# A change to a kernel

A Trainium2 kernel in raw Bass. Each change is traced through the code before it is run; then its result is given, and at the end why.

## The inputs

From the reference program:

~~~python
kernel_name = 'mk_conv_preact_d4_conv_nhwc768_r4_ed9d26'
~~~

The reference program's inputs, by name, type and shape:

~~~text
x: float32 [2, 48, 48, 192]
L0_conv_registers: float32 [16, 192]
L0_conv_qkv_w: float32 [576, 192]
L0_conv_qkv_b: float32 [576]
L0_conv_out_w: float32 [192, 192]
L0_conv_out_b: float32 [192]
L1_conv_in_proj_w: float32 [192, 192]
L1_conv_conv_w: float32 [96, 1, 3, 3]
L1_conv_conv_b: float32 [96]
L1_conv_x_proj_w: float32 [4, 44, 96]
L1_conv_dt_projs_w: float32 [4, 96, 12]
L1_conv_dt_projs_b: float32 [4, 96]
L1_conv_A_logs: float32 [384, 16]
L1_conv_Ds: float32 [384]
L1_conv_out_norm_g: float32 [96]
L1_conv_out_norm_b: float32 [96]
L1_conv_out_proj_w: float32 [192, 96]
L2_conv_in_proj_w: float32 [192, 192]
L2_conv_conv_w: float32 [96, 1, 3, 3]
L2_conv_conv_b: float32 [96]
L2_conv_x_proj_w: float32 [4, 44, 96]
L2_conv_dt_projs_w: float32 [4, 96, 12]
L2_conv_dt_projs_b: float32 [4, 96]
L2_conv_A_logs: float32 [384, 16]
L2_conv_Ds: float32 [384]
L2_conv_out_norm_g: float32 [96]
L2_conv_out_norm_b: float32 [96]
L2_conv_out_proj_w: float32 [192, 96]
L3_conv_qkv_w: float32 [192, 576]
L3_conv_qkv_b: float32 [576]
L3_conv_proj_w: float32 [192, 192]
L3_conv_proj_b: float32 [192]
L3_conv_rel_pos_h: float32 [31, 16]
L3_conv_rel_pos_w: float32 [31, 16]
~~~

## The kernel

This version passes the check below. Parts that the changes do not touch are left out, as marked.

~~~python
from contextlib import ExitStack
import numpy as np
import concourse.bass as bass
from concourse import mybir
F32 = mybir.dt.float32
F16 = mybir.dt.float16
BF16 = mybir.dt.bfloat16
ALU = mybir.AluOpType
ACT = mybir.ActivationFunctionType
AX_X = mybir.AxisListType.X
B, H, W, C = 2, 48, 48, 192
L = H * W
TOK = B * L
CP, CC = 96, 2
# ... lines 15 to 19 left out
CH = 512
LCH = [(s, min(CH, L - s)) for s in range(0, L, CH)]
TCH = [(s, CH) for s in range(0, TOK, CH)]
NREG = 16
WIN = 7
PH, PW = 8, 16
NPH, NPW = H // PH, W // PW
NPT = NPH * NPW
KH, KW = PH + WIN - 1, PW + WIN - 1
CUTS = [(0, 5), (5, 5), (10, 4)]
WK = KH * KW
LK = L + NREG
DI, NS, DT_R, ND = 96, 16, 12, 4
QUARTER = HD ** -0.5
A_MOST, DT_LEAST = 2.0 ** 115, 2.0 ** -109
class Chain:
    def __init__(self, eng, sem, base=0):
        self.eng, self.sem, self.base, self.n = eng, sem, base, 0
    def __call__(self, ins):
        self.n += 1
        ins.then_inc(self.sem, 1)
        self.eng.wait_ge(self.sem, self.base + self.n)
# ... lines 42 to 51 left out
    def sb(self, name, shape, dtype=F32):
        return self.stack.enter_context(self.nc.sbuf_tensor(f"{self.name}_{name}", shape, dtype))
    def ps(self, name, shape, dtype=F32):
        return self.stack.enter_context(self.nc.psum_tensor(f"{self.name}_{name}", shape, dtype))
    def sem(self, name):
        self.sems.append(self.nc.alloc_semaphore(f"{self.name}_{name}"))
        return self.sems[-1]
    def block(self):
        return self.nc.Block()
def group_norm(nc, name, X, XN, group_mean, load=None):
# ... lines 62 to 72 left out
        loaded = s.sem("loaded")
        channel_ready, gm_ready, spread_ready, gv_ready = (
            s.sem(n) for n in ("channel", "gm", "spread", "gv"))
        var_ready, sd_ready, affine_ready, own = (s.sem(n) for n in ("var", "sd", "affine", "own"))
# ... lines 77 to 81 left out
                def _(sp):
                    load(sp, loaded)
# ... lines 84 to 116 left out
            def _(pe):
                pe.wait_ge(channel_ready, 1)
                pe.matmul(gm_ps[:, 0:CC * B], group_mean[:, :], mv[:, :, 0], start=True, stop=True)\
                  .then_inc(gm_ready, 1)
                pe.wait_ge(spread_ready, 1)
                pe.matmul(gv_ps[:, 0:CC * B], group_mean[:, :], spread[:], start=True, stop=True)\
                  .then_inc(gv_ready, 1)
            @block.scalar
            def _(act):
                act.wait_ge(var_ready, 1)
                act.activation(sd[:], sd[:], ACT.Sqrt).then_inc(sd_ready, 1)
                act.wait_ge(affine_ready, 1)
                for n, (c, b) in enumerate(parts):
                    if n % 2 == 0:
                        act.activation(XN[:, c, b * L:(b + 1) * L], X[:, c, b * L:(b + 1) * L],
                                       ACT.Identity, scale=rstd[:, n:n + 1], bias=shift[:, n:n + 1])\
                           .then_inc(xn_act, 1)
                act.wait_ge(xn_act, 2)
def out_projection(nc, name, X, OT, wT, bias_dram, rows, chunks):
    with Scope(nc, name) as s:
        w_sb = s.sb("w", [rows, chunks, C])
        b_sb = s.sb("b", [CP, CC])
        acc = [s.ps(f"acc{i}", [CP, CH]) for i in range(4)]
        loaded, ready, added = s.sem("loaded"), s.sem("ready"), s.sem("added")
        jobs = [(m, at, w) for m in range(CC) for at, w in TCH]
        with s.block() as block:
            @block.sync
            def _(sp):
                sp.dma_start(w_sb[:], wT.rearrange("(k p) n -> p k n", p=rows)).then_inc(loaded, 16)
                if bias_dram is not None:
                    with nc.allow_non_contiguous_dma(reason="a bias column"):
                        sp.dma_start(b_sb[:], bias_dram.rearrange("(c p) -> p c", p=CP)).then_inc(loaded, 16)
                sp.wait_ge(loaded, 32 if bias_dram is not None else 16)
            @block.tensor
            def _(pe):
                pe.wait_ge(loaded, 32 if bias_dram is not None else 16)
                for n, (m, at, w) in enumerate(jobs):
                    if n >= 4:
                        pe.wait_ge(added, n - 3)
                    for k in range(chunks):
                        mm = pe.matmul(acc[n % 4][:, 0:w], w_sb[:, k, m * CP:(m + 1) * CP],
                                       OT[:, k, at:at + w], start=k == 0, stop=k == chunks - 1)
                    mm.then_inc(ready, 1)
            @block.vector
            def _(dve):
                for n, (m, at, w) in enumerate(jobs):
                    dve.wait_ge(ready, n + 1)
                    x = X[:, m, at:at + w]
                    if bias_dram is not None:
                        dve.scalar_tensor_tensor(x, acc[n % 4][:, 0:w], b_sb[:, m:m + 1], x,
                                                 ALU.add, ALU.add).then_inc(added, 1)
                    else:
                        dve.tensor_tensor(x, acc[n % 4][:, 0:w], x, ALU.add).then_inc(added, 1)
                dve.wait_ge(added, len(jobs))
def qk_projection(nc, name, XN, wT, bias_dram, parts_dram, regs=None, q_keep=None, early=(),
                  patches=False):
# ... lines 173 to 175 left out
        w_sb = s.sb("w", [CP, CC, 2 * C])
# ... lines 177 to 181 left out
        acc = [s.ps(f"acc{i}", [CP, CH]) for i in range(4)]
        loaded, ready, valued, rounded, split = (
            s.sem(n) for n in ("loaded", "ready", "valued", "rounded", "split"))
# ... lines 185 to 187 left out
        jobs = []
# ... lines 189 to 214 left out
            def _(pe):
                pe.wait_ge(loaded, n_loads)
                for n, (slot, q, c, b, at, w, is_reg) in enumerate(jobs):
                    if n >= 4:
                        pe.wait_ge(valued, n - 3)
                    for k in range(CC):
                        rhs = r_sb[:, k, :] if is_reg else XN[:, k, b * L + at:b * L + at + w]
                        mm = pe.matmul(acc[n % 4][:, 0:w], w_sb[:, k, q * C + c * CP:q * C + (c + 1) * CP],
                                       rhs, start=k == 0, stop=k == CC - 1)
                    mm.then_inc(ready, 1)
# ... lines 225 to 258 left out
            def _(act):
                for n, (slot, q, c, b, at, w, _) in enumerate(jobs):
                    act.wait_ge(valued, n + 1)
                    if slot >= 2:
                        act.wait_ge(stored[slot % 2], 32 * (slot // 2))
                    act.activation(stored_order(n, hi[:, slot % 2, at:at + w]), home(n, value(n)), ACT.Copy)\
                       .then_inc(rounded, 1)
def v_projection(nc, name, XN, wT, bias_dram, V, regs=None):
    with Scope(nc, name) as s:
        w_sb = s.sb("w", [CP, CC, C])
        bias = s.sb("bias", [128, C])
        r_sb = s.sb("r", [CP, CC, NREG])
        acc = [s.ps(f"acc{i}", [128, CH]) for i in range(4)]
        loaded, ready, done = s.sem("loaded"), s.sem("ready"), s.sem("done")
        n_loads = 32 + (16 if regs is not None else 0)
        jobs = [(n, 128) for n in range(TOK // 128)] + ([(TOK // 128, NREG)] if regs is not None else [])
        with s.block() as block:
            @block.sync
            def _(sp):
                sp.dma_start(w_sb[:], wT.rearrange("(k p) n -> p k n", p=CP)[:, :, 2 * C:3 * C]).then_inc(loaded, 16)
                sp.dma_start(bias[:], bias_dram[2 * C:3 * C].rearrange("(a n) -> a n", a=1).to_broadcast([128, C]))\
                  .then_inc(loaded, 16)
                if regs is not None:
                    sp.dma_start(r_sb[:], regs.rearrange("(k p) n -> p k n", p=CP)).then_inc(loaded, 16)
                sp.wait_ge(loaded, n_loads)
            @block.tensor
            def _(pe):
                pe.wait_ge(loaded, n_loads)
                for n, (tile, rows) in enumerate(jobs):
                    if n >= 4:
                        pe.wait_ge(done, n - 3)
                    for k in range(CC):
                        src = XN[:, k, tile * 128:(tile + 1) * 128] if rows == 128 else r_sb[:, k, :]
                        mm = pe.matmul(acc[n % 4][0:rows, 0:C], src, w_sb[:, k, :], start=k == 0, stop=k == CC - 1)
                    mm.then_inc(ready, 1)
            @block.vector
            def _(dve):
                dve.wait_ge(loaded, n_loads)
                for n, (tile, rows) in enumerate(jobs):
                    dve.wait_ge(ready, n + 1)
                    dve.tensor_tensor(V[0:rows, tile, :, 0:HD], acc[n % 4][0:rows, 0:C].rearrange("p (h d) -> p h d", d=HD),
                                      bias[0:rows, :].rearrange("p (h d) -> p h d", d=HD), ALU.add)\
                       .then_inc(done, 1)
                dve.wait_ge(done, len(jobs))
# ... lines 303 to 308 left out
def image_of(ap):
    return ap.rearrange("p (h w) -> p h w", w=W)
def layer0_attention(nc, parts_dram, V, mask_d, eye_bf_d, eye, o_dram, sum_dram):
    HPB = 4
    UP = NPT
    U = 2 * UP
    NQ = U // 2
    QP = NQ // 2
    WKR = WK + NREG
    PQ = PH * PW
    VO = HD + 1
    ROWS = [n * KW + (NREG if k == len(CUTS) - 1 else 0) for k, (_, n) in enumerate(CUTS)]
# ... lines 321 to 323 left out
    with Scope(nc, "l0a") as s:
        Q = [s.sb(f"q{i}", [3 * HD, L], F16) for i in range(HPB)]
        K = [s.sb(f"k{i}", [3 * HD, LK], F16) for i in range(HPB)]
        VH = [s.sb(f"vh{i}", [110, NPT, len(CUTS), VO]) for i in range(HPB)]
# ... lines 328 to 330 left out
        P = s.sb("p", [PQ, 2, 2, WKR])
# ... lines 332 to 336 left out
        consts, ones_set, cleared = s.sem("consts"), s.sem("ones_set"), s.sem("cleared")
        loaded = [s.sem(f"loaded{i}") for i in range(HPB)]
        v_ready = [s.sem(f"v_ready{i}") for i in range(HPB)]
        stored = [s.sem(f"stored{i}") for i in range(2)]
        scored, maxed, exped, evac_dve, evac_act, summed, o_taken = (
            s.sem(n) for n in ("scored", "maxed", "exped", "evac_dve", "evac_act", "summed", "o_taken"))
        turned = [s.sem(f"turned{x}") for x in range(2)]
# ... lines 344 to 352 left out
        with s.block() as block:
# ... lines 354 to 398 left out
            def _(pe):
# ... lines 400 to 402 left out
                def scores(i, u):
# ... lines 404 to 407 left out
                    for x in range(2):
# ... lines 409 to 414 left out
                        mm = pe.matmul(out[:, x, WK:WKR], q, K[e][:, L:LK], start=False, stop=True)
                    mm.then_inc(scored, 1)
                def turn(i, u):
                    pe.wait_ge(exped, i * U + u + 1 + LEAD)
                    for x, evacuated in enumerate((evac_dve, evac_act)):
                        pe.wait_ge(evacuated, i * U + u + LEAD)
                        for c, (r0, _) in enumerate(CUTS):
                            mm = pe.transpose(t_ps[0:ROWS[c], x, c, :], P[:, u % 2, x, r0 * KW:r0 * KW + ROWS[c]],
                                              eye[0:PQ, 0:PQ])
                        mm.then_inc(turned[x], 1)
                def values(i, n):
# ... lines 426 to 428 left out
                    for c in range(len(CUTS)):
                        for g in range(4):
# ... lines 431 to 434 left out
                            mm = pe.matmul(o_ps[n % 2][32 * g:32 * g + VO, 0:PQ], VH[e][0:ROWS[c], p0 + x, c, :],
# ... lines 436 to 447 left out
            def _(dve):
# ... lines 449 to 451 left out
                for x in stored:
                    dve.sem_inc(x, 1)
                def top(i, u):
                    dve.wait_ge(scored, i * U + u + 1 + LEAD)
                    dve.wait_ge(exped, i * U + u + LEAD - 1)
                    dve.tensor_reduce(nmax[:, u % 2, :], s_ps[u % 2][:, :, 0:WKR], AX_X, ALU.max,
                                      negate=True).then_inc(maxed, 1)
                def take(i, u):
                    dve.wait_ge(turned[0], i * U + u + 1 + LEAD)
# ... lines 461 to 467 left out
                with dve.Fori(0, B * JB) as i:
                    for u in range(U + 2):
                        if u < U:
# ... lines 471 to 473 left out
                        if 1 <= u <= U:
                            take(i, u - 1)
            @block.scalar
            def _(act):
                lead(act, exped, evac_act)
                def exps(i, u):
                    act.wait_ge(maxed, i * U + u + 1 + LEAD)
                    for x in turned:
                        act.wait_ge(x, i * U + u + LEAD - 1)
                    for x in range(2):
                        last = act.activation(P[:, u % 2, x, :], s_ps[u % 2][:, x, 0:WKR], ACT.Exp,
                                              bias=nmax[:, u % 2, x:x + 1])
                    last.then_inc(exped, 1)
                def take(i, u):
                    act.wait_ge(turned[1], i * U + u + 1 + LEAD)
                    act.wait_ge(summed, i * NQ + u // 2 - 1 + LEAD)
                    evacuate(lambda o, p: act.activation(o, p, ACT.Copy), u, 1).then_inc(evac_act, 1)
                with act.Fori(0, B * JB) as i:
                    for u in range(U + 1):
                        if u < U:
# ... lines 494 to 517 stand in the diff
                sp.dma_start(w_sb[:], t[pre + "in_wT"].rearrange("(k p) n -> p k n", p=CP)).then_inc(loaded, 16)
                sp.dma_start(cw[:], t[pre + "conv_w"]).then_inc(loaded, 16)
                sp.dma_start(cb[:], t[pre + "conv_b"]).then_inc(loaded, 16)
                for n, (b, r) in enumerate(strips):
                    sp.wait_ge(z_moved, n + 1)
                    at = b * L + r * W
                    sp.dma_start(z_dram[:, at:at + STRIP], z[:, n % 2, :]).then_inc(z_stored[n % 2], 16)
                for x in z_stored:
                    sp.wait_ge(x, 16 * n_s // 2)
# ... lines 527 to 542 stand in the diff
            @block.scalar
# ... lines 544 to 560 stand in the diff
                       .then_inc(turned, 1)
                act.wait_ge(turned, B)
            @block.vector
# ... lines 564 to 583 stand in the diff
    LEAD = 4
    XR = 80
    with Scope(nc, name) as s:
        wx = s.sb("wx", [DI, ND, CP])
        wdt = s.sb("wdt", [DT_R, ND, DI])
        bdt = s.sb("bdt", [DI, ND])
        Dk = s.sb("dk", [DI, ND])
        dsum = s.sb("dsum", [DI, 1])
        skip = s.sb("skip", [DI, L])
        XD = s.sb("xd", [CP, 2, L])
        T = s.sb("t", [DI, 2, L])
        E = s.sb("e", [DI, 2, L])
        Wb = s.sb("wb", [DI, 2, L])
        parts = {k: s.sb(f"parts_{k}", [CP, 3, L], BF16) for k in ("x", "t", "u")}
        xd_ps = [s.ps(f"xd{i}", [CP, CH]) for i in range(4)]
        dt_ps = [s.ps(f"dt{i}", [DI, CH]) for i in range(4)]
        loaded = s.sem("loaded")
        xd_made, xd_taken, dt_made, dt_taken = (s.sem(n) for n in ("xd_made", "xd_taken", "dt_made", "dt_taken"))
        absed, exped, plus1, delta, logged, softed, dt_done, du_done, dt_held = (
            s.sem(n) for n in ("absed", "exped", "plus1", "delta", "logged", "softed", "dt_done", "du_done",
# ... lines 604 to 612 left out
        def lead(eng, *sems):
            for x in sems:
                eng.sem_inc(x, LEAD)
# ... lines 616 to 619 left out
        def source(k, b):
            return (UT if k % 2 else U)[:, bass.ds(b, 1), :]
        with s.block() as block:
            @block.sync
            def _(sp):
                sp.dma_start(wx[:], t[pre + "xwT"].rearrange("k p n -> p k n")).then_inc(loaded, 16)
                sp.dma_start(wdt[:], t[pre + "dtwT"].rearrange("k p n -> p k n")).then_inc(loaded, 16)
                sp.dma_start(bdt[:], t[pre + "dtb"]).then_inc(loaded, 16)
                sp.dma_start(Dk[:], t[pre + "D"]).then_inc(loaded, 16)
                with sp.Fori(0, B) as b:
# ... lines 630 to 632 left out
                    for k in range(ND):
# ... lines 634 to 639 left out
                        for w, d in (("u", du_dram), ("t", dt_dram)):
                            sp.wait_ge(low[w], n + 1 + LEAD)
                            for c in range(3):
                                for tl in range(3):
                                    dst = d[bass.ds(at, 1), :, c, :, tl, :].rearrange("a g c l -> (a g) c l")
# ... lines 645 to 669 left out
            def _(act):
# ... lines 671 to 674 left out
                def project(b, k):
# ... lines 676 to 793 left out
def ssm_scan(nc, name, t, pre, dt_dram, du_dram, bc_dram, y_dram):
    LEAD = 16
    NG, NT = 4, 3
# ... lines 797 to 801 left out
    with Scope(nc, name) as s:
        E4 = s.sb("e4", [128, 128], BF16)
        EN = s.sb("en", [3 * NS, 128], BF16)
        SUM = s.sb("sum", [128, NG, 32])
        A = s.sb("a", [128, ND * NG * NT])
        AO = s.sb("ao", [128, 2 * NG * NT])
        DT = s.sb("dt", [128, NT, L], BF16)
        DU = s.sb("du", [128, NT, L], BF16)
        BC = s.sb("bc", [3 * NS, 2, L], BF16)
        REP = [[s.sb(f"rep{d}{j}", [128, L]) for j in range(2)] for d in range(2)]
        dA = s.sb("da", [128, 2, L])
        S = s.sb("s", [128, NB, L])
# ... lines 814 to 816 left out
        consts = s.sem("consts")
        loaded = [s.sem(f"loaded{g}") for g in range(NG)]
# ... lines 819 to 847 left out
        with s.block() as block:
# ... lines 849 to 951 left out
            def _(act):
# ... lines 953 to 964 left out
                with act.Fori(0, B) as b:
                    with act.Fori(0, 2) as o:
# ... lines 967 to 971 left out
                        for r, (kind, d, n, c) in enumerate(uses):
# ... lines 973 to 975 left out
                            src = ring[r % 3][:, 0:w]
                            act.wait_ge(restored, i * R + r + 1 + R)
                            if kind == "bc":
                                if n == 0 and c == 0:
                                    act.wait_ge(weighted, i * UN + UN + (0 if d else NG * NT))
                                act.activation(REP[d][n][:, at:at + w], src, ACT.Copy).then_inc(act_took, 1)
# ... lines 982 to 996 left out
            def _(dve):
# ... lines 998 to 1000 left out
                dve.wait_ge(consts, 64)
                dve.tensor_scalar(A[:], A[:], 88.0, None, ALU.min).then_inc(a_capped, 1)
                dve.wait_ge(a_exped, 1)
                dve.tensor_scalar(A[:], A[:], A_MOST, -1.0, ALU.min, ALU.mult).then_inc(a_turned, 1)
                with dve.Fori(0, B * 2) as i:
                    for n in range(UN):
# ... lines 1007 to 1011 left out
                        for c, (at, w) in enumerate(CHK):
                            r = index["du", d, n, c]
                            dve.wait_ge(restored, i * R + r + 1 + R)
                            dve.tensor_tensor(S[:, n % NB, at:at + w], ring[r % 3][:, 0:w],
                                              REP[d][0][:, at:at + w], ALU.mult).then_inc(dve_took, 1)
                        a, v = taken_by(index["du", d, n, NK - 1])
                        dve.wait_ge(act_took, i * PER_A + a + LEAD)
                        dve.wait_ge(dve_took, i * PER_V + v + LEAD)
                        dve.tensor_tensor_scan(way(S[:, n % NB, :], d), way(dA[:, n % 2, :], d),
                                               way(S[:, n % NB, :], d), 0.0, ALU.mult, ALU.add)\
                           .then_inc(scanned, 1)
            @block.gpsimd
            def _(pool):
                lead(pool, weighted)
                with pool.Fori(0, B * 2) as i:
                    for n in range(UN):
                        d, _, _ = place(n)
# ... lines 1029 to 1128 stand in the diff
    with Scope(nc, name) as s:
        table = s.sb("table", [CP, 2, HPC // 2, 2 * H - 1, 2])
        hi = s.sb("hi", [CP, 2, B, L], F16)
        lo = s.sb("lo", [CP, 2, B, L], F16)
        acc = [s.ps(f"acc{i}", [CP, CH]) for i in range(4)]
        loaded, ready, rounded, split = (s.sem(n) for n in ("loaded", "ready", "rounded", "split"))
        stored = [s.sem(f"stored{i}") for i in range(2)]
        rows = [(kind, p) for kind in range(2) for p in range(HPC // 2)]
        NR = len(rows)
        STORES = 16 * 2 * B
        NGR = H // RG
        jobs = [(r, g) for r in range(NR) for g in range(NGR)]
        J = len(jobs)
        def lead(eng, *sems):
            for x in sems:
                eng.sem_inc(x, LEAD)
        def banked(n):
            return acc[n % 4][:, 0:RG * B * H].rearrange("p (x b k) -> p x b k", b=B, k=H)
        def home(n, buf):
            r, g = jobs[n]
            im = buf[:, r % 2, :, :].rearrange("p b (h w) -> p b h w", w=W)
# ... lines 1150 to 1152 left out
        with s.block() as block:
            @block.sync
            def _(sp):
                sp.dma_start(table[:], t["l3_rel"]).then_inc(loaded, 16)
                with sp.Fori(0, CC) as c:
                    for r, (kind, p) in enumerate(rows):
                        sp.wait_ge(split, c * J + (r + 1) * NGR + LEAD)
                        for b in range(B):
                            head = c * HPC + b * NH + 2 * p
                            for part, buf in enumerate((hi, lo)):
                                sp.dma_start(rel_dram[kind][part][bass.ds(head, 2), :, :].rearrange("e k l -> k e l"),
                                             buf[:, r % 2, b, :]).then_inc(stored[r % 2], 16)
# ... lines 1165 to 1167 left out
            def _(pe):
                pe.wait_ge(loaded, 16)
                lead(pe, ready)
                with pe.Fori(0, CC) as c:
                    for n, (r, g) in enumerate(jobs):
# ... lines 1173 to 1175 left out
                        for x in range(RG):
# ... lines 1177 to 1179 left out
                            mm = pe.matmul(acc[n % 4][:, x * B * H:(x + 1) * B * H], lhs, rhs, start=True, stop=True)
                        mm.then_inc(ready, 1)
            @block.scalar
            def _(act):
                lead(act, rounded)
                for x in stored:
                    act.sem_inc(x, 1)
                with act.Fori(0, CC) as c:
                    for n, (r, g) in enumerate(jobs):
                        act.wait_ge(ready, c * J + n + 1 + LEAD)
                        if g == 0:
                            act.wait_ge(stored[r % 2], c * (STORES * NR // 2) + r // 2 * STORES + 1)
                        act.activation(home(n, hi), banked(n), ACT.Copy).then_inc(rounded, 1)
            @block.vector
            def _(dve):
                lead(dve, split)
                with dve.Fori(0, CC) as c:
                    for n, (r, g) in enumerate(jobs):
                        dve.wait_ge(rounded, c * J + n + 1 + LEAD)
                        dve.tensor_tensor(home(n, lo), banked(n), home(n, hi), ALU.subtract).then_inc(split, 1)
def layer3_attention(nc, t, parts_dram, rel_dram, V, eye, o_dram, sum_dram):
# ... lines 1201 to 1214 left out
    with Scope(nc, "l3a") as s:
        QA = [s.sb(f"qa{i}", [128, L], F16) for i in range(2)]
        QB = [s.sb(f"qb{i}", [ROW_SHIFT + 1, L], F16) for i in range(2)]
        KA = [s.sb(f"ka{i}", [128, L], F16) for i in range(2)]
        KB = [s.sb(f"kb{i}", [ROW_SHIFT + 1, L], F16) for i in range(2)]
        VH = [s.sb(f"vh{i}", [128, KT, ONE]) for i in range(2)]
        P = s.sb("p", [128, 4, 2, CH])
# ... lines 1222 to 1231 left out
        consts, ones_set = s.sem("consts"), s.sem("ones_set")
        loaded = [s.sem(f"loaded{i}") for i in range(2)]
# ... lines 1234 to 1236 left out
        scored, exped, summed, o_taken, misc_made, misc_taken, mx_made, mx_taken, m_made, m16_made = (
            s.sem(n) for n in ("scored", "exped", "summed", "o_taken", "misc_made", "misc_taken", "mx_made",
                               "mx_taken", "m_made", "m16_made"))
# ... lines 1240 to 1392 left out
            def _(act):
                lead(act, exped)
                with act.Fori(0, BH // HPB) as i:
                    for g in range(ST):
                        w = LCH[g % SPH // PAIRS][1]
                        act.wait_ge(scored, i * ST + g + 1 + ST)
                        before = quad_of[g - 4] + 1 if g >= 4 else 0
                        act.wait_ge(summed, i * HPB * NQD + before + 2 * NQD)
                        act.activation(P[:, g % 4, :, 0:w], s_ps[g % 2][:, :, 0:w], ACT.Exp).then_inc(exped, 1)
# ... lines 1402 to 1459 left out
def load_output(nc, name, o_dram, sum_dram, inv_dram, OT, patches=False):
    with Scope(nc, name) as s:
# ... lines 1462 to 1468 left out
        loaded = [s.sem(f"loaded{i}") for i in range(len(rows))]
        spread = [s.sem(f"spread{i}") for i in range(len(rows))]
        flat = lambda d: d[:, :].rearrange("a l -> (a l)").rearrange("(p n) -> p n", p=128)
        with s.block() as block:
# ... lines 1473 to 1487 left out
            def _(dve):
                dve.wait_ge(sums_loaded, 16)
                dve.reciprocal(INV[:], SUMS[:]).then_inc(inverted, 1)
                for r, (c, b) in enumerate(rows):
                    dve.wait_ge(loaded[r], 16)
                    dve.wait_ge(spread[r], 16 * HPC)
                    strips = NPH if patches else 1
# ... lines 1495 to 1502 left out
def build(nc, t, out):
    with ExitStack() as outer:
# ... lines 1505 to 1508 left out
        eye = g.sb("eye", [128, 128])
        ones_mean = g.sb("ones_mean", [DI, DI])
# ... lines 1511 to 1518 left out
            sp.dma_start(eye[:], t["eye"]).then_inc(sem, 16)
            sp.dma_start(ones_mean[:], t["ones_mean"]).then_inc(sem, 16)
        load.total = 16 * (CC * B + 3)
        with Scope(nc, "l0") as s0:
# ... lines 1523 to 1529 left out
            def patch_loads():
                def transfer(dst, src):
                    return lambda sp: sp.dma_start(dst.rearrange("p h e -> p (h e)"), src).then_inc(v_loaded, 16)
                loads = []
                reg_at = CUTS[-1][1] * KW
                for b in range(B):
                    for p in range(NPT):
                        _, (kr, kc), _ = window_of(p)
                        for c, (r0, nr) in enumerate(CUTS):
                            src = v_dram[b * L:(b + 1) * L, :].rearrange("(h w) e -> h w e", w=W)
# ... lines 1540 to 1544 left out
            with Scope(nc, "l0n") as sn:
                XN = sn.sb("xn", [CP, CC, TOK])
                group_norm(nc, "gn0", X, XN, group_mean, load)
                with Scope(nc, "l0vt") as sv:
                    VT = sv.sb("vt", [128, TOK // 128 + 1, NH, HD])
                    v_projection(nc, "l0v", XN, t["l0_wT"], t["L0_conv_qkv_b"], VT, regs=t["l0_regsT"])
                    with nc.Block() as block:
                        @block.sync
                        def _(sp):
                            half = TOK // 256
                            for k in range(2):
                                sp.dma_start(
                                    v_dram[0:TOK, :].rearrange("(n p) e -> p n e", p=128)[:, k * half:(k + 1) * half, :],
                                    VT[:, k * half:(k + 1) * half, :, :].rearrange("p n h e -> p n (h e)"))\
                                  .then_inc(v_stored, 16)
                            sp.dma_start(v_dram[TOK:TOK + NREG, :],
                                         VT[0:NREG, TOK // 128, :, :].rearrange("p h e -> p (h e)")).then_inc(v_stored, 16)
                            sp.wait_ge(v_stored, 48)
                qk_projection(nc, "l0qk", XN, t["l0_wT"], t["L0_conv_qkv_b"], parts, regs=t["l0_regsT"],
# ... lines 1564 to 1566 left out
                def _(sp):
                    sp.wait_ge(v_loaded, 16 * B * NPT * (len(CUTS) + 1))
            layer0_attention(nc, parts, V, t["l0_mask"], t["eye_bf"], eye, o_dram, sum_dram)
        with Scope(nc, "l0o") as so:
            OT = so.sb("ot", [CP, CC, TOK])
            load_output(nc, "l0t", o_dram, sum_dram, inv_dram, OT, patches=True)
            out_projection(nc, "l0p", X, OT, t["l0_owT"], t["L0_conv_out_b"], CP, CC)
        for layer in (1, 2):
            pre = f"l{layer}_"
            z_dram = dram(pre + "z", [DI, TOK], F32)
            skip_dram = dram(pre + "skip", [B, DI, L], F32)
            dt_dram = dram(pre + "dtp", [B * ND, 4, 3, 8, 3, L], BF16)
            du_dram = dram(pre + "dup", [B * ND, 4, 3, 8, 3, L], BF16)
            bc_dram = dram(pre + "bcp", [B * ND * 2, 3, NS, L], BF16)
            y_dram = dram(pre + "y", [B * 2 + 1, DI, L], F32)
            with Scope(nc, pre + "u") as su:
                U = su.sb("u", [DI, B, L])
                UT = su.sb("ut", [DI, B, L])
# ... lines 1585 to 1596 stand in the diff
        o_dram = dram("l3_out", [B * C, L], F32)
        sum_dram = dram("l3_sums", [BH, L], F32)
        inv_dram = dram("l3_inverses", [BH, L], F32)
        with Scope(nc, "l3") as s3:
            V = s3.sb("v", [128, TOK // 128, NH, HD])
            with Scope(nc, "l3q") as sq:
                QF = sq.sb("qf", [CP, CC, TOK])
                with Scope(nc, "l3n") as sn:
                    XN = sn.sb("xn", [CP, CC, TOK])
                    group_norm(nc, "gn3", X, XN, group_mean)
                    v_projection(nc, "l3v", XN, t["l3_wT"], t["l3_b"], V)
                    qk_projection(nc, "l3qk", XN, t["l3_wT"], t["l3_b"], parts, q_keep=QF)
                rel_terms(nc, "l3r", QF, t, rel)
            layer3_attention(nc, t, parts, rel, V, eye, o_dram, sum_dram)
# ... lines 1611 to 1617 left out
            def _(sp):
                for c in range(CC):
                    sp.dma_start(out[c * CP:(c + 1) * CP, :], X[:, c, :]).then_inc(stored, 16)
                sp.wait_ge(stored, 16 * CC)
def shape_constants():
# ... lines 1623 to 1626 left out
    k["ones_mean"] = np.full((DI, DI), 1.0 / DI, np.float32)
# ... lines 1628 to 1656 left out
def kernel(**inputs):
# ... lines 1658 to 1660 left out
    turned = lambda m: np.ascontiguousarray(m.T)
# ... lines 1662 to 1702 left out
~~~

## The check

Each version is built for the chip and then run in the instruction-level simulator with its race detector on. The run must end, and the outputs must be finite and agree with the reference within bounds. A version can fail by a data race, a semaphore race, a deadlock, NaN or inf, wrong values, a read of memory that it has not written, or a refusal by the build. The simulator fills memory that was never written with NaN and refuses most reads of bytes that still belong to an earlier tile. The race detector takes semaphore waits and drains, with what follows from them, as order. Queue order serves between TensorE's matmuls and transposes, except in the row-tile case below; on another engine it does not order a compute instruction's write after an earlier compute instruction's read, whatever the distance. It also counts as data races, when nothing orders them, two engines on one PSUM bank and 32-partition quadrant, reads included; two matmuls from different row tiles of one tiling mode into one bank and quadrant; and two Pool instructions in which different Q7 cores both read or both write the same 16 partitions, the cores being counted from each operand's start partition. A wait on an engine's compute instruction covers its earlier compute instructions. Most reads of SBUF or PSUM bytes last written under another tensor's name are refused, padding included.

## Change 1, to the kernel above

~~~diff
--- before.py
+++ after.py
@@ -494,24 +494,37 @@
                             exps(i, u)
                         if u >= 1:
                             take(i, u - 1)
-def ssm_conv(nc, name, XN, t, pre, U, UT, z_dram):
+def ssm_conv(nc, name, XN, t, pre, U, UT, z_dram, eye):
     PADW = W + 2
     STRIP = PH * W
+    E_MOST = 3e38
     with Scope(nc, name) as s:
         w_sb = s.sb("w", [CP, CC, 2 * DI])
         cw = s.sb("cw", [DI, 9])
         cb = s.sb("cb", [DI, 1])
+        diag = s.sb("diag", [DI, 9, DI])
         pad = s.sb("pad", [DI, B, H + 2, PADW])
         z = s.sb("z", [DI, 2, STRIP])
         conv = s.sb("conv", [DI, B, L])
         e = s.sb("e", [DI, B, L])
-        acc = [s.ps(f"acc{i}", [DI, CH]) for i in range(4)]
-        loaded, padded, ready, placed, z_moved, z_stored0, z_stored1 = (
-            s.sem(n) for n in ("loaded", "padded", "ready", "placed", "z_moved", "z_stored0", "z_stored1"))
-        z_stored = (z_stored0, z_stored1)
-        convolved, own, exped, gated, turned = (s.sem(n) for n in ("convolved", "own", "exped", "gated", "turned"))
+        x_ps = [s.ps(f"x{i}", [DI, CH]) for i in range(3)]
+        z_ps = [s.ps(f"zp{i}", [DI, CH]) for i in range(3)]
+        c_ps = [s.ps(f"c{i}", [DI, CH]) for i in range(2)]
+        loaded, padded, x_ready, placed, z_ready, z_moved, diag_made, taps_summed = (
+            s.sem(n) for n in ("loaded", "padded", "x_ready", "placed", "z_ready", "z_moved", "diag_made",
+                               "taps_summed"))
+        z_stored = [s.sem(f"z_stored{i}") for i in range(2)]
+        tapped, own, strip_moved, exped, raised, logged, sigmoid, gated, turned = (
+            s.sem(n) for n in ("tapped", "own", "strip_moved", "exped", "raised", "logged", "sigmoid", "gated",
+                               "turned"))
         strips = [(b, r) for b in range(B) for r in range(0, H, PH)]
         n_s = len(strips)
+        PE_STRIPS = [(1, r) for r in range(2 * PH, H, PH)]
+        DVE_UNITS = [(0, 0), (0, 2 * PH), (0, 4 * PH), (1, 0)]
+        UNIT = 2 * PH
+        Z_PER = n_s // len(PE_STRIPS)
+        def placed_for(b, last_row):
+            return b * (H // PH) + min(last_row, H - 1) // PH + 1
         with s.block() as block:
             @block.sync
             def _(sp):
@@ -527,16 +540,31 @@
             @block.tensor
             def _(pe):
                 pe.wait_ge(loaded, 48)
-                for n, (b, r) in enumerate(strips):
-                    if n >= 2:
-                        pe.wait_ge(placed, n - 1)
-                        pe.wait_ge(z_moved, n - 1)
+                def project(n, half, out, done):
+                    b, r = strips[n]
                     at = b * L + r * W
-                    for half in range(2):
-                        for k in range(CC):
-                            mm = pe.matmul(acc[2 * (n % 2) + half][:, 0:STRIP], w_sb[:, k, half * DI:(half + 1) * DI],
-                                           XN[:, k, at:at + STRIP], start=k == 0, stop=k == CC - 1)
-                        mm.then_inc(ready, 1)
+                    for k in range(CC):
+                        mm = pe.matmul(out[:, 0:STRIP], w_sb[:, k, half * DI:(half + 1) * DI],
+                                       XN[:, k, at:at + STRIP], start=k == 0, stop=k == CC - 1)
+                    mm.then_inc(done, 1)
+                for n in range(n_s):
+                    if n >= 3:
+                        pe.wait_ge(placed, n - 2)
+                    project(n, 0, x_ps[n % 3], x_ready)
+                pe.wait_ge(diag_made, 1)
+                for j, (b, r) in enumerate(PE_STRIPS):
+                    for n in range(j * Z_PER, (j + 1) * Z_PER):
+                        if n >= 3:
+                            pe.wait_ge(z_moved, n - 2)
+                        project(n, 1, z_ps[n % 3], z_ready)
+                    pe.wait_ge(placed, placed_for(b, r + PH))
+                    if j >= 2:
+                        pe.wait_ge(strip_moved, j - 1)
+                    for k in range(9):
+                        mm = pe.matmul(c_ps[j % 2][:, 0:STRIP].rearrange("p (h w) -> p h w", w=W), diag[:, k, :],
+                                       pad[:, b, r + k // 3:r + k // 3 + PH, k % 3:k % 3 + W],
+                                       start=k == 0, stop=k == 8)
+                    mm.then_inc(taps_summed, 1)
             @block.gpsimd
             def _(pool):
                 pool.memset(pad[:], 0.0).then_inc(padded, 1)
@@ -544,17 +572,30 @@
             def _(act):
                 act.wait_ge(padded, 1)
                 for n, (b, r) in enumerate(strips):
-                    act.wait_ge(ready, 2 * n + 1)
+                    act.wait_ge(x_ready, n + 1)
                     act.activation(pad[:, b, 1 + r:1 + r + PH, 1:1 + W],
-                                   acc[2 * (n % 2)][:, 0:STRIP].rearrange("p (h w) -> p h w", w=W), ACT.Copy)\
+                                   x_ps[n % 3][:, 0:STRIP].rearrange("p (h w) -> p h w", w=W), ACT.Copy)\
                        .then_inc(placed, 1)
-                    act.wait_ge(ready, 2 * n + 2)
-                    if n >= 2:
-                        act.wait_ge(z_stored[n % 2], 16 * (n // 2))
-                    act.activation(z[:, n % 2, :], acc[2 * (n % 2) + 1][:, 0:STRIP], ACT.Copy).then_inc(z_moved, 1)
+                act.wait_ge(loaded, 48)
+                for j, (b, r) in enumerate(PE_STRIPS):
+                    for n in range(j * Z_PER, (j + 1) * Z_PER):
+                        act.wait_ge(z_ready, n + 1)
+                        if n >= 2:
+                            act.wait_ge(z_stored[n % 2], 16 * (n // 2))
+                        act.activation(z[:, n % 2, :], z_ps[n % 3][:, 0:STRIP], ACT.Copy).then_inc(z_moved, 1)
+                    act.wait_ge(taps_summed, j + 1)
+                    act.activation(conv[:, b, r * W:(r + PH) * W], c_ps[j % 2][:, 0:STRIP], ACT.Identity,
+                                   bias=cb[:, 0:1]).then_inc(strip_moved, 1)
                 for b in range(B):
-                    act.wait_ge(convolved, b + 1)
+                    act.wait_ge(tapped, 3 + b)
+                    act.wait_ge(strip_moved, len(PE_STRIPS) * b)
                     act.activation(e[:, b, :], conv[:, b, :], ACT.Exp, scale=-1.0).then_inc(exped, 1)
+                for b in range(B):
+                    act.wait_ge(raised, b + 1)
+                    act.activation(e[:, b, :], e[:, b, :], ACT.Ln).then_inc(logged, 1)
+                for b in range(B):
+                    act.wait_ge(logged, b + 1)
+                    act.activation(e[:, b, :], e[:, b, :], ACT.Exp, scale=-1.0).then_inc(sigmoid, 1)
                 for b in range(B):
                     act.wait_ge(gated, b + 1)
                     act.activation(image_of(UT[:, b, :]), U[:, b, :].rearrange("p (h w) -> p w h", w=W), ACT.Copy)\
@@ -564,20 +605,24 @@
             def _(dve):
                 link = Chain(dve, own)
                 dve.wait_ge(loaded, 48)
-                for b in range(B):
-                    dve.wait_ge(placed, n_s // B * (b + 1))
-                    c = image_of(conv[:, b, :])
+                for k in range(9):
+                    mk = dve.tensor_scalar(diag[:, k, :], eye[0:DI, 0:DI], cw[:, k:k + 1], None, ALU.mult)
+                mk.then_inc(diag_made, 1)
+                for b, r in DVE_UNITS:
+                    dve.wait_ge(placed, placed_for(b, r + UNIT))
+                    c = image_of(conv[:, b, :])[:, r:r + UNIT, :]
                     for k in range(9):
-                        src = pad[:, b, k // 3:k // 3 + H, k % 3:k % 3 + W]
+                        src = pad[:, b, r + k // 3:r + k // 3 + UNIT, k % 3:k % 3 + W]
                         if k == 0:
                             link(dve.tensor_scalar(c, src, cw[:, 0:1], cb[:, 0:1], ALU.mult, ALU.add))
                         else:
                             link(dve.scalar_tensor_tensor(c, src, cw[:, k:k + 1], c, ALU.mult, ALU.add))
-                    dve.sem_inc(convolved, 1)
+                    dve.sem_inc(tapped, 1)
                 for b in range(B):
                     dve.wait_ge(exped, b + 1)
-                    link(dve.tensor_scalar(e[:, b, :], e[:, b, :], 1.0, None, ALU.add))
-                    link(dve.reciprocal(e[:, b, :], e[:, b, :]))
+                    dve.tensor_scalar(e[:, b, :], e[:, b, :], 1.0, E_MOST, ALU.add, ALU.min).then_inc(raised, 1)
+                for b in range(B):
+                    dve.wait_ge(sigmoid, b + 1)
                     dve.tensor_tensor(U[:, b, :], conv[:, b, :], e[:, b, :], ALU.mult).then_inc(gated, 1)
                 dve.wait_ge(gated, B)
 def ssm_prepare(nc, name, t, pre, U, UT, dt_dram, du_dram, bc_dram, skip_dram):
@@ -1029,100 +1074,123 @@
                         pool.wait_ge(scanned, i * UN + n + 1 + LEAD)
                         pool.tensor_tensor(S[:, n % NB, :], S[:, n % NB, :], REP[d][1][:], ALU.mult)\
                             .then_inc(weighted, 1)
-def ssm_gate(nc, name, t, pre, ones_mean, y_dram, skip_dram, z_dram, YG):
+def ssm_gate(nc, name, t, pre, eye, ones_mean, y_dram, skip_dram, z_dram, YG):
+    STRIP = PH * W
+    E_MOST = 3e38
+    LAG = 2
     with Scope(nc, name) as s:
         y = s.sb("y", [DI, B, L])
         yt = s.sb("yt", [DI, B, L])
         sk = s.sb("sk", [DI, B, L])
         z = s.sb("z", [DI, B, L])
+        e = s.sb("e", [DI, B, L])
+        yc = s.sb("yc", [DI, B, L])
         g = s.sb("g", [DI, 1])
         bb = s.sb("b", [DI, 1])
+        eps = s.sb("eps", [DI, 1])
+        centre = s.sb("centre", [DI, DI])
         acc = [s.ps(f"acc{i}", [DI, CH]) for i in range(4)]
         var_ps = [s.ps(f"var{i}", [DI, CH]) for i in range(4)]
         loaded = [s.sem(f"loaded{b}") for b in range(B)]
-        consts, zlink = s.sem("consts"), s.sem("zlink")
-        joined, meaned, centred, squared, varied, eps_added, rooted, normed, scaled, zexp, zgate, done, own = (
-            s.sem(n) for n in ("joined", "meaned", "centred", "squared", "varied", "eps_added", "rooted",
-                               "normed", "scaled", "zexp", "zgate", "done", "own"))
-        jobs = [(b, at, w) for b in range(B) for at, w in LCH]
-        NJ = len(LCH)
+        z_loaded = [s.sem(f"z_loaded{b}") for b in range(B)]
+        consts, centre_made = s.sem("consts"), s.sem("centre_made")
+        centred, kept, squared, varied, logged, rooted, scaled, done = (
+            s.sem(n) for n in ("centred", "kept", "squared", "varied", "logged", "rooted", "scaled", "done"))
+        zexped, zraised, zlogged, zsigmoid, zgated = (
+            s.sem(n) for n in ("zexped", "zraised", "zlogged", "zsigmoid", "zgated"))
+        jobs = [(b, r * W) for b in range(B) for r in range(0, H, PH)]
+        NJ = len(jobs)
+        PER = NJ // B
+        def piece(buf, n):
+            b, at = jobs[n]
+            return buf[:, b, at:at + STRIP]
         with s.block() as block:
             @block.sync
             def _(sp):
-                for b in range(B):
-                    for dst, src in ((y, y_dram[2 * b + 1]), (yt, y_dram[2 * b + 2]), (sk, skip_dram[b]),
-                                     (z, z_dram[:, b * L:(b + 1) * L])):
-                        sp.dma_start(dst[:, b, :], src).then_inc(loaded[b], 16)
                 sp.dma_start(g[:], t[pre + "norm_g"]).then_inc(consts, 16)
                 sp.dma_start(bb[:], t[pre + "norm_b"]).then_inc(consts, 16)
-            @block.gpsimd
-            def _(pool):
                 for b in range(B):
-                    pool.wait_ge(loaded[b], 64)
-                    pool.tensor_tensor(y[:, b, :], y[:, b, :], sk[:, b, :], ALU.add).then_inc(own, 1)
+                    sp.dma_start(z[:, b, :], z_dram[:, b * L:(b + 1) * L]).then_inc(z_loaded[b], 16)
                 for b in range(B):
-                    pool.wait_ge(zexp, b + 1)
-                    pool.wait_ge(scaled, NJ * (b + 1))
-                    pool.wait_ge(zgate, b + 1)
-                    pool.tensor_tensor(YG[:, 0, b * L:(b + 1) * L], yt[:, b, :], z[:, b, :], ALU.mult).then_inc(done, 1)
-                pool.wait_ge(done, B)
+                    for dst, src in ((y, y_dram[2 * b + 1]), (yt, y_dram[2 * b + 2]), (sk, skip_dram[b])):
+                        sp.dma_start(dst[:, b, :], src).then_inc(loaded[b], 16)
             @block.tensor
             def _(pe):
-                for n, (b, at, w) in enumerate(jobs):
-                    pe.wait_ge(joined, b + 1)
-                    if n >= 4:
-                        pe.wait_ge(centred, n - 3)
-                    pe.matmul(acc[n % 4][:, 0:w], ones_mean[:], y[:, b, at:at + w], start=True, stop=True)\
-                      .then_inc(meaned, 1)
-                for n, (b, at, w) in enumerate(jobs):
+                pe.wait_ge(centre_made, 2)
+                def take_variance(n):
                     pe.wait_ge(squared, n + 1)
                     if n >= 4:
-                        pe.wait_ge(eps_added, n - 3)
-                    pe.matmul(var_ps[n % 4][:, 0:w], ones_mean[:], yt[:, b, at:at + w], start=True, stop=True)\
+                        pe.wait_ge(logged, n - 3)
+                    pe.matmul(var_ps[n % 4][:, 0:STRIP], ones_mean[:], piece(y, n), start=True, stop=True)\
                       .then_inc(varied, 1)
+                for n in range(NJ + LAG):
+                    if n < NJ:
+                        b, at = jobs[n]
+                        if n % PER == 0:
+                            pe.wait_ge(loaded[b], 48)
+                        if n >= 4:
+                            pe.wait_ge(kept, n - 3)
+                        turned = yt[:, b, :].rearrange("p (w h) -> p h w", h=H)[:, at // W:at // W + PH, :]
+                        out = acc[n % 4][:, 0:STRIP]
+                        pe.matmul(out, centre[:], piece(y, n), start=True, stop=False)
+                        pe.matmul(out, centre[:], piece(sk, n), start=False, stop=False)
+                        pe.matmul(out.rearrange("p (h w) -> p h w", w=W), centre[:], turned, start=False, stop=True)\
+                          .then_inc(centred, 1)
+                    if n >= LAG:
+                        take_variance(n - LAG)
             @block.scalar
             def _(act):
-                act.wait_ge(consts, 32)
                 for b in range(B):
-                    act.wait_ge(loaded[b], 64)
-                    act.wait_ge(own, b + 1)
-                    act.activation(sk[:, b, :], z[:, b, :], ACT.Exp, scale=-1.0).then_inc(zexp, 1)
-                for n, (b, at, w) in enumerate(jobs):
-                    act.wait_ge(centred, n + 1)
-                    act.activation(yt[:, b, at:at + w], y[:, b, at:at + w], ACT.Square).then_inc(squared, 1)
-                for n, (b, at, w) in enumerate(jobs):
-                    act.wait_ge(eps_added, n + 1)
-                    act.activation(yt[:, b, at:at + w], yt[:, b, at:at + w], ACT.Ln).then_inc(rooted, 1)
-                    act.wait_ge(rooted, 2 * n + 1)
-                    act.activation(yt[:, b, at:at + w], yt[:, b, at:at + w], ACT.Exp, scale=-0.5).then_inc(rooted, 1)
-                for n, (b, at, w) in enumerate(jobs):
-                    act.wait_ge(normed, n + 1)
-                    act.activation(yt[:, b, at:at + w], y[:, b, at:at + w], ACT.Identity, scale=g[:, 0:1],
-                                   bias=bb[:, 0:1]).then_inc(scaled, 1)
+                    act.wait_ge(z_loaded[b], 16)
+                    act.activation(e[:, b, :], z[:, b, :], ACT.Exp, scale=-1.0).then_inc(zexped, 1)
+                for b in range(B):
+                    act.wait_ge(zraised, b + 1)
+                    act.activation(e[:, b, :], e[:, b, :], ACT.Ln).then_inc(zlogged, 1)
+                act.wait_ge(centre_made, 2)
+                for n in range(NJ + LAG):
+                    if n < NJ:
+                        act.wait_ge(kept, n + 1)
+                        act.activation(piece(y, n), piece(yc, n), ACT.Square).then_inc(squared, 1)
+                    if n >= LAG:
+                        act.wait_ge(varied, n - LAG + 1)
+                        act.activation(piece(y, n - LAG), var_ps[(n - LAG) % 4][:, 0:STRIP], ACT.Ln, bias=eps[:, 0:1])\
+                           .then_inc(logged, 1)
+                for b in range(B):
+                    act.wait_ge(zlogged, b + 1)
+                    act.activation(e[:, b, :], e[:, b, :], ACT.Exp, scale=-1.0).then_inc(zsigmoid, 1)
+                for n in range(NJ):
+                    act.wait_ge(logged, n + 1)
+                    act.activation(piece(y, n), piece(y, n), ACT.Exp, scale=-0.5).then_inc(rooted, 1)
             @block.vector
             def _(dve):
+                def finish(n):
+                    b, at = jobs[n]
+                    dve.wait_ge(scaled, n + 1)
+                    dve.wait_ge(zgated, b + 1)
+                    dve.scalar_tensor_tensor(YG[:, 0, b * L + at:b * L + at + STRIP], piece(yc, n), bb[:, 0:1], piece(z, n),
+                                             ALU.add, ALU.mult).then_inc(done, 1)
+                dve.memset(eps[:], 1e-5).then_inc(centre_made, 1)
+                dve.tensor_tensor(centre[:], eye[0:DI, 0:DI], ones_mean[:], ALU.subtract).then_inc(centre_made, 1)
+                dve.wait_ge(consts, 32)
                 for b in range(B):
-                    dve.wait_ge(own, b + 1)
-                    dve.tensor_tensor(image_of(y[:, b, :]), image_of(y[:, b, :]),
-                                      yt[:, b, :].rearrange("p (w h) -> p h w", h=H), ALU.add).then_inc(joined, 1)
-                for n, (b, at, w) in enumerate(jobs):
-                    dve.wait_ge(meaned, n + 1)
-                    dve.tensor_tensor(y[:, b, at:at + w], y[:, b, at:at + w], acc[n % 4][:, 0:w], ALU.subtract)\
-                       .then_inc(centred, 1)
-                for b in range(B):
-                    dve.wait_ge(zexp, b + 1)
-                    link = Chain(dve, zlink, 2 * b)
-                    link(dve.tensor_scalar(sk[:, b, :], sk[:, b, :], 1.0, None, ALU.add))
-                    link(dve.reciprocal(sk[:, b, :], sk[:, b, :]))
-                    dve.tensor_tensor(z[:, b, :], z[:, b, :], sk[:, b, :], ALU.mult).then_inc(zgate, 1)
-                for n, (b, at, w) in enumerate(jobs):
-                    dve.wait_ge(varied, n + 1)
-                    dve.tensor_scalar(yt[:, b, at:at + w], var_ps[n % 4][:, 0:w], 1e-5, None, ALU.add)\
-                       .then_inc(eps_added, 1)
-                for n, (b, at, w) in enumerate(jobs):
-                    dve.wait_ge(rooted, 2 * n + 2)
-                    dve.tensor_tensor(y[:, b, at:at + w], y[:, b, at:at + w], yt[:, b, at:at + w], ALU.mult)\
-                       .then_inc(normed, 1)
+                    dve.wait_ge(zexped, b + 1)
+                    dve.tensor_scalar(e[:, b, :], e[:, b, :], 1.0, E_MOST, ALU.add, ALU.min).then_inc(zraised, 1)
+                for n in range(NJ):
+                    dve.wait_ge(centred, n + 1)
+                    dve.tensor_copy(piece(yc, n), acc[n % 4][:, 0:STRIP]).then_inc(kept, 1)
+                for n in range(NJ):
+                    b, _ = jobs[n]
+                    if n % PER == 0:
+                        dve.wait_ge(zsigmoid, b + 1)
+                        dve.tensor_tensor(z[:, b, :], z[:, b, :], e[:, b, :], ALU.mult).then_inc(zgated, 1)
+                    dve.wait_ge(rooted, n + 1)
+                    dve.wait_ge(kept, n + 1)
+                    dve.scalar_tensor_tensor(piece(yc, n), piece(yc, n), g[:, 0:1], piece(y, n), ALU.mult, ALU.mult)\
+                       .then_inc(scaled, 1)
+                    if n >= 1:
+                        finish(n - 1)
+                finish(NJ - 1)
+                dve.wait_ge(done, NJ)
 def rel_terms(nc, name, QF, t, rel_dram):
     RG = 4
     LEAD = 16
@@ -1585,12 +1653,12 @@
                 with Scope(nc, pre + "n") as sn:
                     XN = sn.sb("xn", [CP, CC, TOK])
                     group_norm(nc, f"gn{layer}", X, XN, group_mean)
-                    ssm_conv(nc, pre + "conv", XN, t, pre, U, UT, z_dram)
+                    ssm_conv(nc, pre + "conv", XN, t, pre, U, UT, z_dram, eye)
                 ssm_prepare(nc, pre + "prep", t, pre, U, UT, dt_dram, du_dram, bc_dram, skip_dram)
             ssm_scan(nc, pre + "scan", t, pre, dt_dram, du_dram, bc_dram, y_dram)
             with Scope(nc, pre + "o") as so:
                 YG = so.sb("yg", [DI, 1, TOK])
-                ssm_gate(nc, pre + "gate", t, pre, ones_mean, y_dram, skip_dram, z_dram, YG)
+                ssm_gate(nc, pre + "gate", t, pre, eye, ones_mean, y_dram, skip_dram, z_dram, YG)
                 out_projection(nc, pre + "proj", X, YG, t[pre + "owT"], None, DI, 1)
         parts = [[dram(f"l3_{w}{p}", [B * C, L], F16) for p in range(2)] for w in "qk"]
         rel = [[dram(f"l3_rel{k}{p}", [BH, H, L], F16) for p in range(2)] for k in range(2)]
~~~

### Trace

1. The hunks in order.
 - `ssm_conv`: new `eye` argument, `diag` [96,9,96], 3+3+2 PSUM tensors, new semaphores, and constants `PE_STRIPS`, `DVE_UNITS`, `UNIT`, `Z_PER`.
 - Its tensor block: x projections, then z projections mixed with 9-tap matmuls into `c_ps`.
 - Its scalar block: placement, z moves, strip evacuation, Exp, Ln, Exp.
 - Its vector block: `diag`, taps by units, min with `E_MOST`, gating.
 - `ssm_gate`: rewritten; the Pool block is gone, centring is a matmul, LAG is 2.
 - Two call sites pass `eye`.

2. Geometry. PH=8, W=48, so STRIP=384, inside CH=512 (one 2 KiB bank). n_s=12. `PE_STRIPS` = (1,16),(1,24),(1,32),(1,40), four strips; Z_PER=3. `DVE_UNITS` cover b=0 rows 0-47 and b=1 rows 0-15. Every row of `conv` is written once. PSUM: 3+3+2=8 banks in conv; in gate 4+4=8. Earlier kernel functions also scope their own PSUM; full but not over.

3. Placement. `placed_for(b, last_row)`: for (0,0) the taps read pad rows 0..17, image rows up to 16, strip index 2, so three placements: 0+16//8+1=3. For (0,16): row 32 gives 5. For (0,32): 48 clipped to 47 gives 6. For (1,0): 6+3=9. PE j=0: (1,16), last read pad row 16+2+7=25, image row 24, needs strip 3 of b=1: 6+24//8+1=10. j=3: 6+5+1=12. Later strips write disjoint rows of `pad`, so no overlap with running taps: unit (0,0) reads pad rows to 17; strip 2 writes pad rows 17-24, placed; strip 3 begins at 25. The borders come from the memset, which act waited for, and `placed` follows it.

4. x projections. `if n >= 3: pe.wait_ge(placed, n - 2)`: n=3 reuses x_ps[0] after placed 1, which is strip 0. n=11 waits 9, strip 8, same bank 2. z: n=3 waits z_moved 1, likewise. c_ps: j=2 waits strip_moved 1, j=3 waits 2. All closed.

5. Does the ordering deadlock? Once `loaded` is met, PE finishes x by act's placements alone, which need only `padded` and x_ready. Then `diag_made` needs DVE, which needs `loaded`. Loop j=0: z 0..2, taps_summed 1. Act j=0: z_ready 1..3; for n=2 z_stored[0]>=16 needs sp's store 0, which waits z_moved 1. Then taps_summed 1. PE j=1: n=3 waits z_moved 1. No cycle. The sp count `16 * n_s // 2`=96 equals six stores per slot.

6. z_stored with slots: act n=2 waits 16, n=4 waits 32 on slot 0; the next DMA on slot 0 is issued only after z_moved, so fills cannot mix. `z_stored` now a list of sems; the retained sp loop uses it identically.

7. `loaded` is shared by three DMAs, waited only at the total 48. Act reads `cb` after its own `act.wait_ge(loaded, 48)`. DVE reads `cw` and `cb` after 48. `eye` was loaded by the load function with total 16*(CC*B+3), before layer 0, where it is used by transposes; its completion is behind the earlier block.

8. `diag`: nine DVE writes, the ninth carries the increment; a wait on an engine's compute instruction covers its earlier compute instructions. The matmul: out[m,·]=sum_k diag[k,m]·pad[k,·]=cw[m]*pad[m]. Moving operand is [96,8,48] strided, 384 columns. Output rearranged to [96,8,48]. Accumulation k==0 start to k==8 stop, with z projections in other banks. Tap index k//3, k%3 matches the DVE form. Bias is added through Identity with `cb`.

9. `tapped`: `dve.sem_inc(tapped, 1)` after link's wait covers completion. Act: b=0 waits tapped 3, b=1 waits 4. Units 0-2 are b=0, unit 3 is b=1. `strip_moved` waits 0 and 4. `wait_ge(...,0)` is trivially met. For b=1, act reads its own `conv` writes after strip_moved 4. Each semaphore has one incrementing engine. Does unit 3 of conv writing b=1 rows 0-15 overlap act's strips at rows 16-47? Disjoint.

10. Link across units: each link waits base+n, so own increments in sequence. In the DVE end loop, `conv` by act for b=1 is read by DVE after `sigmoid` b+1, which act reaches after strip_moved 4. PE's reads of `pad` precede nothing that writes the rows they read.

11. Values: sigmoid = exp(-ln(1+exp(-x))). `tensor_scalar(..., 1.0, E_MOST, ALU.add, ALU.min)`: in plain arithmetic, leaving aside what the simulator refuses on the way, if exp overflowed to inf, min gives 3e38, below FLT_MAX 3.4e38, Ln about 88.7, Exp about 3e-39, subnormal or zero, finite. Does the inf turn up on the way? The previous form also let exp produce inf into `e`, and moderate drawn inputs do not reach -88. The Ln range on the chip has no limit that the Trainium skill states. `E_MOST` is a legal fp32 immediate.

12. WAR on `e`: act Exp writes e, DVE raises after exped, act Ln after raised, act Exp waits `logged` b+1 on itself, DVE reads after sigmoid. U write then `gated`, UT. `turned` >= B waits remain. The name `turned` in gate is a local AP, no clash.

13. Gate loads. y, yt, sk to loaded[b], 48; z to z_loaded[b], 16; g and bb to `consts`, 32. PE waits loaded[b] 48 at n=0 and n=6. The sp block has no closing wait, but every load is waited by another engine, and DVE's last `done` >= NJ ends behind them.

14. Centring. `centre` = I − ones/96; symmetric, so lhsT needs no transpose. Three matmuls accumulate y, sk and turned. `turned` = yt viewed "p (w h) -> p h w", rows at//W..+8: shape [96,8,48], inner step 48 elements; legal, merely slow. start=True only on the first; the rearranged output names the same 384 columns. fp32 matmul takes fp32 operands. `centre_made` counts eps and centre on one engine, waited at 2.

15. Reuse of `y`: act writes Square into piece(y,n) after kept n+1. kept follows centred n+1, which follows PE's read of piece(y,n). So the PE read is ordered transitively. Variance matmul n reads piece(y,n) after squared n+1. Then act Ln overwrites piece(y,n) after varied n+1: ordered. Act Ln reads var_ps; PE reuses after logged n-3: bank n%4 at n=4 needs logged 1. Good.

16. acc reuse: n=4 waits kept 1; n=11 waits kept 8. PE loop trip n=2 issues centring 2, then take_variance(0) needs squared 1. Act trip 0: kept 1, squared 1; trip 2: squared 3, then varied 1. PE's trip 2 centring 2 precedes variance 0, so kept 3 is available. Does act trip n need kept n+1 while PE waits? PE trip n needs squared n-1 only. Trips 12, 13 just drain. No cycle.

17. DVE: kept loop needs centred only, placed after the zraised loop that needs zexped, which needs only z loads. Act waits zraised before centre work; DVE had issued centre earlier. Then zsigmoid: act issues it after its LAG loop; DVE reaches zgated n=0 after all kept, and b=1 at n=6, after zsigmoid 2. Rooted loop on act is after. No cycle.

18. DVE same-engine hazards: z write (zgated) read by finish after zgated b+1. piece(yc,n) read after `dve.wait_ge(kept, n + 1)`, scaled write, finish waits scaled n+1. WAR: in-place write of yc by scaled against act's Square read of yc: rooted n+1 follows it on act with squared earlier. zgated's in-place z write against act's Exp read of z: zexped waited before. finish(5) runs in trip 6 after zgated 2 was issued, waiting 1: met. `eps` read by act after centre_made 2. In-place scalar_tensor_tensor at same addresses is elementwise aligned. All start at partition 0, so no split-quadrant inputs.

19. Numerics: Ln(var+eps), Exp(-0.5·) gives rstd; (yc·g·rstd + bb)·silu(z) matches the old order. Transcendental in-place act Exp on piece(y,n) waits logged n+1. PSUM start/stop accumulation sits in one bank alone.

20. Space. Conv adds 9·96·4=3456 bytes to: pad 2·50·50·4=20000, conv 18432, e 18432, z 3072, w 1536, U and UT 36864, XN 36864, X 36864, globals (`eye`, `ones_mean` and others) near 2 KiB: about 177 KiB, below 208. Gate: y, yt, sk, z, e, yc 6·18432=110592, YG 18432, X 36864: 166 KiB. U and UT lie in a scope that ends after prepare. Both fit. Semaphores: conv 8+2+9=19, released per scope presumably as in the rest; total not printed.

21. Weighing: riskiest new access is act's Square over piece(y,n), which PE reads in place; `act.wait_ge(kept, n + 1)` closes it through `centred`. Second is the PE tap read of `pad`, closed by `placed_for`. No fault is met on any traced path; the residual risk is in rounding and in the unprinted scope code. The forecast is that it passes.

Verdict before the run: it passes the check (chance of passing: 85 in 100).

### Result

The version passed the check. It also gave the right result on a Trainium2 chip.

## Why change 1 passed

A near version failed with a data race:

~~~text
PsumBankConflict: PSUM bank conflict (core 0): Activation READ(l1_gate_acc0) and the earlier DVE READ(l1_gate_acc0) both use PSUM bank 0, partitions 0-31, and nothing orders them: the earlier instruction is DVE instruction #1716 and engine Activation is only synchronized with DVE instructions through #1715.
Prior Instruction I-8542 : DVE TensorCopy wait:S[l1_gate_centred]>=1 out=[dt.float32@l1_gate_yc_set:[[4608, 96], [1, 384]]] in=[dt.float32@l1_gate_acc0_set:[[512, 96], [1, 384]]]  update:S[l1_gate_kept]++1
[cut]
~~~

From that version to this one:

~~~diff
--- before.py
+++ after.py
@@ -1131,5 +1131,4 @@
                         if n >= 4:
                             pe.wait_ge(kept, n - 3)
-                            pe.wait_ge(squared, n - 3)
                         turned = yt[:, b, :].rearrange("p (w h) -> p h w", h=H)[:, at // W:at // W + PH, :]
                         out = acc[n % 4][:, 0:STRIP]
@@ -1151,6 +1150,6 @@
                 for n in range(NJ + LAG):
                     if n < NJ:
-                        act.wait_ge(centred, n + 1)
-                        act.activation(piece(y, n), acc[n % 4][:, 0:STRIP], ACT.Square).then_inc(squared, 1)
+                        act.wait_ge(kept, n + 1)
+                        act.activation(piece(y, n), piece(yc, n), ACT.Square).then_inc(squared, 1)
                     if n >= LAG:
                         act.wait_ge(varied, n - LAG + 1)
~~~

The easiest place to break is `acc` in `ssm_gate`: PE writes each bank, and both DVE's copy and the Square want the centred values. In this version DVE alone reads it, with `dve.tensor_copy(piece(yc, n), acc[n % 4][:, 0:STRIP])`. The Square waits on `act.wait_ge(kept, n + 1)` and reads `piece(yc, n)` in SBUF, so Activation never touches `acc`.

In the near version the Square waited only on `act.wait_ge(centred, n + 1)` and read `acc[n % 4]`. DVE's copy starts on the same semaphore: I-8542 waits for `l1_gate_centred` >= 1 and increments `l1_gate_kept`. Nothing ordered the two readers. The message names that pair: Activation's read of `l1_gate_acc0` against DVE instruction #1716, on bank 0, partitions 0-31, with Activation synchronized only through #1715.

The deciding rule is in the check's text and the message: two engines on one bank and quadrant must be ordered, reads included. The Trainium skill's PSUM page reports the same collision on hardware, with wrong data for colliding reads; the near version on a chip is not run.

PE's extra `pe.wait_ge(squared, n - 3)` guarded the bank against Activation's read. With that read gone, `pe.wait_ge(kept, n - 3)` covers the only reader.

The trace in hindsight. The forecast was right. Steps 15 and 16 decided it: they follow `centred`, `kept` and `squared` and the reuse of `acc`. They never asked whether two engines read one `acc` bank, the risk that the near version met.

False:
- Step 11, "Ln about 88.7": ln(3e38) is about 88.60.
- Step 16, "PE trip n needs squared n-1 only": it also waits for `kept` n-3 from n=4 and `logged` n-5 from n=6. Both are met, so no cycle forms.
- Step 20, "about 177 KiB": its terms give 177,568 bytes, 173.4 KiB. "166 KiB": 165,888 bytes, 162 KiB.
- Step 19, "matches the old order": the old code formed (y·rstd)·g + bb, the new one (yc·g)·rstd + bb. The algebra is the same, but the order of the products, and so the rounding, is not.

Step 11's "moderate drawn inputs do not reach -88" was a guess; steps 7 and 20 leaned partly on left-out lines. The pass settles the space, semaphore and finiteness doubts for the inputs run.

To carry over. When a change gives a PSUM result a second consumer on another engine, check that the two reads of that bank and quadrant are ordered with each other, not only after the matmul; a read of the first consumer's SBUF copy behind its semaphore does this.
